# A change to a kernel

A Trainium2 kernel in raw Bass. Each change is traced through the code before it is run; then its result is given, and at the end why.

## The inputs

From the reference program:

~~~python
kernel_name = 'mk_adj_preln_d1_adj_r2_b6136f'
_drawn_inputs = setup_inputs
def setup_inputs(seed: int=0):
    np.random.seed(seed)
    _w = jnp.asarray
    def _rec_inputs():
        import jax
        import jax.numpy as jnp
        _gk = jax.random.key(seed)
        x = 0.0002141 + 1 * jax.random.normal(jax.random.fold_in(_gk, 1), (8192, 64), jnp.float32)
        _w = (1.0 + jnp.arange(8192, dtype=jnp.float32)) ** (-0.5)
        _w = _w / _w.mean()
        _pij = jnp.clip(0.000976562 * _w[:, None] * _w[None, :], 0.0, 1.0)
        _a = jax.random.uniform(jax.random.fold_in(_gk, 2), (8192, 8192)) < _pij
        _a = jnp.logical_or(_a, jnp.eye(8192, dtype=bool))
        _af = _a.astype(jnp.float32)
        _af = _af * jax.random.uniform(jax.random.fold_in(_gk, 3), (8192, 8192), jnp.float32, 0.05, 1)
        adj = _af
        return (x, adj)
    x, adj = _rec_inputs()
    def _L0_gnn_setup():
        import jax, jax.numpy as jnp
        import numpy as np
        N, D = (6144, 64)
        def _ggc(x, adj, W, wih, whh, bih, bhh):
            m = adj @ (x @ W)
            gi = m @ wih.T + bih
            gh = x @ whh.T + bhh
            i_r, i_z, i_n = jnp.split(gi, 3, axis=-1)
            h_r, h_z, h_n = jnp.split(gh, 3, axis=-1)
            r = jax.nn.sigmoid(i_r + h_r)
            z = jax.nn.sigmoid(i_z + h_z)
            n = jnp.tanh(i_n + r * h_n)
            return (1.0 - z) * n + z * x
        key = jax.random.key(seed)
        ks = jax.random.split(key, 8)
        s = 1.0 / np.sqrt(D)
        return {'x': jax.random.normal(ks[0], (N, D), jnp.float32), 'adj': jax.random.uniform(ks[1], (N, N), jnp.float32), 'W1': jax.random.normal(ks[2], (D, D), jnp.float32) * s, 'wih1': jax.random.normal(ks[3], (3 * D, D), jnp.float32) * s, 'whh1': jax.random.normal(ks[4], (3 * D, D), jnp.float32) * s, 'bih1': jnp.zeros((3 * D,), jnp.float32), 'bhh1': jnp.zeros((3 * D,), jnp.float32), 'W2': jax.random.normal(ks[5], (D, D), jnp.float32) * s, 'wih2': jax.random.normal(ks[6], (3 * D, D), jnp.float32) * s, 'whh2': jax.random.normal(ks[7], (3 * D, D), jnp.float32) * s, 'bih2': jnp.zeros((3 * D,), jnp.float32), 'bhh2': jnp.zeros((3 * D,), jnp.float32)}
    _L0_gnn_all = _L0_gnn_setup()
    _L0_gnn_in = {k: v for k, v in _L0_gnn_all.items() if k in ('W1', 'wih1', 'whh1', 'bih1', 'bhh1', 'W2', 'wih2', 'whh2', 'bih2', 'bhh2')}
    del _L0_gnn_all
    return {'x': x, 'adj': adj, 'L0_gnn_W1': _L0_gnn_in['W1'], 'L0_gnn_wih1': _L0_gnn_in['wih1'], 'L0_gnn_whh1': _L0_gnn_in['whh1'], 'L0_gnn_bih1': _L0_gnn_in['bih1'], 'L0_gnn_bhh1': _L0_gnn_in['bhh1'], 'L0_gnn_W2': _L0_gnn_in['W2'], 'L0_gnn_wih2': _L0_gnn_in['wih2'], 'L0_gnn_whh2': _L0_gnn_in['whh2'], 'L0_gnn_bih2': _L0_gnn_in['bih2'], 'L0_gnn_bhh2': _L0_gnn_in['bhh2']}
def setup_inputs(seed=0):
    import zlib
    import numpy as np
    out = dict(_drawn_inputs(seed))
    spreads = {'L0_gnn_bih1': (0.0, 0.328),
     'L0_gnn_bhh1': (0.0, 0.573),
     'L0_gnn_bih2': (0.0, 0.33),
     'L0_gnn_bhh2': (0.0, 0.543)}
    factors = {}
    for name, (base, spread) in spreads.items():
        noise = np.random.default_rng([zlib.crc32(name.encode()), seed]).standard_normal(out[name].shape)
        drawn = base * np.exp(spread * noise) if base else spread * noise
        out[name] = jnp.asarray(drawn.astype(out[name].dtype))
    for name, factor in factors.items():
        out[name] = (out[name] * factor).astype(out[name].dtype)
    return out
~~~

## The kernel

This version passes the check below. Parts that the changes do not touch are left out, as marked.

~~~python
import concourse.bass as bass
from concourse import mybir
from contextlib import ExitStack
def adjacency_gru_two_layers(nc: bass.Bass, adj: bass.AP, x: bass.AP, consts: bass.AP, out: bass.AP):
    fp32, bf16 = mybir.dt.float32, mybir.dt.bfloat16
    ALU, ACT, AX = mybir.AluOpType, mybir.ActivationFunctionType, mybir.AxisListType
    N, D = 8192, 64
    P = 128
    BLK = 512
    NB = N // BLK
    C = BLK // P
    FAR = NB - 2
    RING = FAR // 2
    STAGES = 2
    TILES = NB * NB
    EARLY = RING
    LAG = EARLY + 2
    TURNS = NB // 2
    HALF = NB * C // 2
    PIECES = [(0, 1), (1, 4), (4, 8), (8, 12), (12, 16)]
    EPS = 1e-5
    Y2, Y1 = slice(0, D), slice(D, 2 * D)
    LO, HI = slice(0, D), slice(D, 2 * D)
    WG = [slice(0, 256), slice(256, 512)]
    BIAS = [slice(512, 768), slice(768, 1024)]
    BHH = [slice(1024, 1152), slice(1152, 1280)]
    W = [slice(1280, 1344), slice(1344, 1408)]
    IDENT = slice(1408, 1536)
    ctx = ExitStack()
    with ctx:
        def sb(name, shape, dt=fp32):
            return ctx.enter_context(nc.sbuf_tensor(name, shape, dt))
        def pb(name, shape):
            return ctx.enter_context(nc.psum_tensor(name, shape, fp32))
        def sem(name):
            return ctx.enter_context(nc.semaphore(name))
        cst = sb("cst", [P, 1536])
        eps = sb("eps", [P, 1])
        zeros = sb("zeros", [P, BLK], bf16)
        y = sb("y", [P, NB, C, 2 * D])
        feat = sb("feat", [P, NB, BLK])
        h_tok = sb("h_tok", [P, NB * C, D])
        ring = sb("ring", [P, RING, C, BLK])
        near = sb("near", [P, 2, C, BLK])
        diag = sb("diag", [P, C, BLK])
        stage = sb("stage", [P, STAGES, C, 2 * D])
        early_stage = sb("early_stage", [P, STAGES, C, D])
# ... lines 48 to 56 left out
        h_mix = sb("h_mix", [P, C, D])
        h_new = sb("h_new", [P, C, D])
        hT_pair = sb("hT_pair", [P, 2, C // 2, P])
        y2_new = sb("y2_new", [P, C, D])
        ln_stat = sb("ln_stat", [P, 3, NB * C])
        x_out = near.rearrange("p s c (k d) -> p (s c k) d", d=D)
        ln_sq = [buf.rearrange("p c (k d) -> p (c k) d", d=D) for buf in (diag[:, :, :], near[:, 1])]
        acc_low = pb("acc_low", [P, BLK])
        acc_up = pb("acc_up", [P, BLK])
        acc_a = pb("acc_a", [P, BLK])
        acc_b = pb("acc_b", [P, BLK])
        g_ps = pb("g_ps", [P, C, 256])
        acc_early = g_ps[:, 0:2, :].rearrange("p c n -> p (c n)")
        t_ps = pb("t_ps", [P, BLK])
        y_ps = pb("y_ps", [P, BLK])
        def t_part(bank):
            return bank[:, 0:2 * P].rearrange("p (k n) -> p k n", n=P)
        def y_parts(t_bank, y_bank):
            return (y_bank[:, 0:2 * D].rearrange("p (k d) -> p k d", d=D),
                    t_bank[:, 2 * P:2 * P + 2 * D].rearrange("p (k d) -> p k d", d=D))
        turn_banks = ((acc_low, acc_up), (acc_b, acc_a))
        t_banks, y_banks = (t_ps, acc_low, acc_a), (y_ps, acc_up, acc_b)
        consts_in = sem("consts_in")
        x_in = [sem(f"x_in{k}") for k in range(len(PIECES))]
        zeros_set = sem("zeros_set")
        eps_set = sem("eps_set")
        x_squared = sem("x_squared")
        x_centred = sem("x_centred")
        squares_summed = sem("squares_summed")
        std_ready = sem("std_ready")
        h0_ready = sem("h0_ready")
        h0_transposed = sem("h0_transposed")
        h0T_copied = sem("h0T_copied")
        even_kept = sem("even_kept")
        odd_kept = sem("odd_kept")
        y1_multiplied = sem("y1_multiplied")
        y1_copied = sem("y1_copied")
        ring_in = [sem(f"ring_in{k}") for k in range(RING)]
        early_in = [sem(f"early_in{k}") for k in range(RING)]
        early_stage_ready = sem("early_stage_ready")
        early_done = sem("early_done")
# ... lines 98 to 101 left out
        stage_ready = sem("stage_ready")
        tile_done = sem("tile_done")
        up_read = sem("up_read")
        low_read = sem("low_read")
# ... lines 106 to 108 left out
        cat_h = sem("cat_h")
# ... lines 110 to 133 left out
        pool_passed = sem("pool_passed")
# ... lines 135 to 137 left out
        def again_stage(q):
            return early_stage[:, 0] if q == RING - 1 else stage[:, q % STAGES, :, Y2]
        def chunks_of(row, odd):
            return row.rearrange("p (k o n) -> p k o n", o=2, n=P)[:, :, odd, :]
        def within(v, low, high):
            if isinstance(v, int):
                return v
            return nc.s_assert_within(v, low, high, skip_runtime_bounds_check_because="the branch taken bounds it")
        def since_lag(t):
            return within((t - LAG) & (NB - 1), 0, NB - 1 - LAG)
        @block.sync
        def _(sp):
            for k, (b0, b1) in enumerate(PIECES):
                sp.dma_start(h_tok[:, b0 * C:b1 * C, :], x[:, b0 * C:b1 * C, :]).then_inc(x_in[k], 16)
                if k == 1:
                    sp.dma_start(cst[:, :], consts).then_inc(consts_in, 16)
            for q in range(RING):
                sp.dma_start(ring[:, q], adj[0, q]).then_inc(ring_in[q], 16)
            def load_held(t):
                slot = sp.snap(t & 1)
                sp.wait_ge(held_read, t + 1)
                sp.sem_inc(sp_passed, 1)
                sp.dma_start(near[:, slot], adj[t, NB - 1]).then_inc(near_in, 16)
                sp.dma_start(diag[:, :, :], adj[t, NB - 2]).then_inc(diag_in, 16)
            with sp.Fori(0, NB) as t:
                with sp.If(t < LAG):
                    for n in range(FAR):
                        if n == RING:
                            load_held(t)
                        sp.wait_ge(tile_done, NB * t + n + 1)
                        sp.sem_inc(sp_passed, 1)
                        row = t if n < RING else sp.snap(within(t + 1, 1, LAG))
                        sp.dma_start(ring[:, n % RING], adj[row, (n + RING) % FAR]).then_inc(ring_in[n % RING], 16)
                with sp.Else():
                    early_row = sp.snap(since_lag(t))
                    for n in range(3 * RING):
                        if n == 2 * RING:
                            load_held(t)
                        if n < RING or (n - RING) % 2 == 0:
                            q = n if n < RING else RING + (n - RING) // 2
                            sp.wait_ge(tile_done, NB * t + q + 1)
                        else:
                            sp.wait_ge(early_done, EARLY * early_row + (n - RING) // 2 + 2)
                        sp.sem_inc(sp_passed, 1)
                        k = n % RING
                        if n < 2 * RING:
                            if n % 2 == 0:
                                sp.dma_start(ring[:, k], adj[t, RING + n // 2]).then_inc(ring_in[k], 16)
                            else:
                                sp.dma_start(ring[:, k], adj[early_row, n // 2]).then_inc(early_in[n // 2], 16)
                        else:
                            with sp.If(t < NB - 1):
                                sp.dma_start(ring[:, k], adj[within(t + 1, LAG, NB - 1), k]).then_inc(ring_in[k], 16)
                            with sp.Else():
                                sp.dma_start(ring[:, k], adj[0, EARLY + k]).then_inc(ring_in[k], 16)
            with sp.Fori(0, TURNS - 1) as j:
                for q in range(RING):
                    sp.wait_ge(tile_done, TILES + RING * j + q + 1)
                    sp.sem_inc(sp_passed, 1)
                    with sp.If(j < 1):
                        if q == 0:
                            sp.dma_start(x_out[:, HALF:, :], x[:, HALF:, :]).then_inc(high_x_in, 16)
                        if q == 4:
                            sp.dma_start(x_out[:, :HALF, :], x[:, :HALF, :]).then_inc(low_x_in, 16)
                    with sp.If(j > q - 1):
                        row_a = sp.snap(within(FAR - 1 - j, TURNS - 1, NB - 1))
                        sp.dma_start(ring[:, q], adj[row_a, q]).then_inc(ring_in[q], 16)
                    with sp.Else():
                        row_b = sp.snap(within(j + 1, 1, TURNS - 2))
                        col = sp.snap(within(RING - 1 + q - j, 0, FAR - 1))
                        sp.dma_start(ring[:, q], adj[row_b, col]).then_inc(ring_in[q], 16)
        @block.gpsimd
        def _(pool):
            def stage_first(s, t, need):
                b = s % STAGES
                if s == NB - 2:
                    g, split = t + 1, NB - 1
                elif s == NB - 1:
                    g, split = t, None
                else:
                    g, split = t + 2 + s, NB - 2 - s
                if split is None or isinstance(t, int):
                    g = g if isinstance(g, int) else pool.snap(g)
                    need()
                    pool.tensor_copy(stage[:, b, :, Y1], y[:, g, :, Y1]).then_inc(stage_ready, 1)
                    return
                with pool.If(t < split):
                    gu = pool.snap(within(g, 0, NB - 1))
                    need()
                    pool.tensor_copy(stage[:, b, :, Y1], y[:, gu, :, Y1]).then_inc(stage_ready, 1)
                with pool.Else():
                    gl = pool.snap(within(g - NB, 0, NB - 1))
                    need()
                    pool.tensor_copy(stage[:, b, :, :], y[:, gl, :, :]).then_inc(stage_ready, 1)
            def stage_early(p, t):
                turn = pool.snap(since_lag(t))
                g = pool.snap(within(t - EARLY + p, 2, NB - 1))
                pool.wait_ge(early_done, EARLY * turn + max(p - STAGES + 1, 0) + 1)
                pool.sem_inc(pool_passed, 1)
                pool.tensor_copy(early_stage[:, p % STAGES, :, :], y[:, g, :, Y2]).then_inc(early_stage_ready, 1)
            def stage_again(q, j):
                with pool.If(j > q):
                    g = pool.snap(within(NB - j + q, LAG, NB - 1))
                    pool.tensor_copy(again_stage(q), y[:, g, :, Y2]).then_inc(stage_ready, 1)
                with pool.Else():
                    pool.tensor_copy(again_stage(q), y[:, q + LAG, :, Y2]).then_inc(stage_ready, 1)
            def keep_h(row, count):
                at = pool.snap(row * C) if not isinstance(row, int) else row * C
                pool.wait_ge(hT_ready, count)
                pool.sem_inc(pool_passed, 1)
                pool.tensor_copy(chunks_of(feat[LO, row], 0), hT_pair[LO, 0])
                pool.tensor_copy(h_tok[:, bass.ds(at, C), :], h_new[:, :, :]).then_inc(h_kept, 1)
            def cat_hidden(row, count):
                pool.wait_ge(gates_done, count + 1)
                pool.sem_inc(pool_passed, 1)
                pool.tensor_copy(cat[LO, :], feat[LO, row]).then_inc(cat_h, 1)
            for s in from_one["pool"]:
                pool.sem_inc(s, 1)
            pool.memset(eps[:, :], EPS).then_inc(eps_set, 1)
            pool.memset(zeros[:, :], 0.0).then_inc(zeros_set, 1)
            for b in range(NB):
                pool.wait_ge(h0T_copied, b + 1)
                pool.tensor_copy(chunks_of(feat[LO, b], 0), hT_pair[LO, b % 2]).then_inc(even_kept, 1)
            pool.wait_ge(y1_copied, 2 * NB)
            for s in range(STAGES):
                stage_first(s, 0, lambda: None)
            with pool.Fori(0, NB) as t:
                for s in range(NB):
                    n = s + STAGES
                    done = pool.snap(NB * t + s + 1)
                    def need():
                        pool.wait_ge(tile_done, done)
                        pool.sem_inc(pool_passed, 1)
                    if n == FAR - 1:
                        pool.wait_ge(y2_ready, 2 * t + 1)
                        pool.sem_inc(pool_passed, 1)
                    if n < NB:
                        stage_first(n, t, need)
                    else:
                        with pool.If(t < NB - 1):
                            stage_first(n - NB, within(t + 1, 1, NB - 1), need)
                    if RING - 1 <= s < FAR - 1:
                        with pool.If(t >= LAG):
                            stage_early(s - (RING - 1), t)
                    if s == FAR - 4:
                        with pool.If(t >= 1):
                            keep_h(pool.snap(within(t - 1, 0, NB - 2)), t)
                    if s == FAR - 2:
                        cat_hidden(t, t)
            pool.wait_ge(tile_done, TILES)
            for q in range(STAGES):
                pool.tensor_copy(again_stage(q), y[:, q + LAG, :, Y2]).then_inc(stage_ready, 1)
            with pool.Fori(0, TURNS) as j:
                for q in range(RING):
                    if q == RING - 1 - STAGES:
                        pool.wait_ge(y2_ready, 2 * NB + 1)
                    pool.wait_ge(tile_done, TILES + RING * j + q + 1)
                    pool.sem_inc(pool_passed, 1)
                    if q + STAGES < RING:
# ... lines 297 to 311 left out
        def _(pe):
            def halves(acc, st, cols, tile, first=False):
                for c in range(C):
                    half = (LO, HI)[c % 2]
                    last = pe.matmul(acc[half, :], st[:, c, cols], tile[:, c, :], start=first and c < 2, stop=True,
                                     skip_group_check=True)
                return last
            def full(acc, st, tile):
                for c in range(C):
                    last = pe.matmul(acc[:, :], st[:, c, :], tile[:, c, :], start=False, stop=True,
                                     skip_group_check=True)
                return last
            def clear(acc):
                pe.matmul(acc[:, :], zeros[:, 0:P], zeros[:, :], start=True, stop=True)
            def gate_products(layer, count):
                pe.wait_ge(cat_h, count)
                pe.wait_ge(cat_m, count)
                for c in range(C):
                    last = pe.matmul(g_ps[:, c, :], cat[:, c * P:(c + 1) * P], cst[:, WG[layer]], start=True,
                                     stop=True)
                last.then_inc(gates_done, 1)
            def transposes(bank, pairs):
                for k in range(C // 2):
                    last = pe.transpose(t_part(bank)[:, k, :], pairs(k), cst[:, IDENT])
                return last
            def y_products(t_bank, y_bank, hT, w):
                for k in range(C // 2):
                    for rows, to in zip((LO, HI), y_parts(t_bank, y_bank)):
                        last = pe.matmul(to[:, k, :], hT[rows, k, :], cst[rows, w], start=True, stop=True)
                return last
            def transpose_h(count):
                pe.wait_ge(h_new_ready, count)
                transposes(t_ps, lambda k: h_new[:, 2 * k:2 * k + 2, :].rearrange("p c d -> p (c d)"))\
                    .then_inc(hT_done, 1)
            def new_y2(count):
                pe.wait_ge(hT_ready, count)
                y_products(t_ps, y_ps, hT_pair[:, 0], W[1]).then_inc(y2_done, 1)
            def held_diag(count):
                pe.wait_ge(y2_new_ready, 2 * count)
                halves(acc_b, y2_new, slice(0, D), diag, first=True).then_inc(diag_m2_done, 1)
            def held_near(parity):
                halves(acc_a, y2_new, slice(0, D), near[:, parity], first=True).then_inc(near_m2_done, 1)
            for s in from_one["pe"]:
                pe.sem_inc(s, 1)
            pe.wait_ge(consts_in, 16)
            def transpose_h0(b):
                piece = [b0 for b0, _ in PIECES if b0 <= b]
                pe.wait_ge(h0_ready, len(piece))
                at = b * C
                transposes(t_banks[b % 3], lambda k: h_tok[:, at + 2 * k:at + 2 * k + 2, :].rearrange("p c d -> p (c d)"))\
                    .then_inc(h0_transposed, 1)
            transpose_h0(0)
            transpose_h0(1)
            for b in range(NB):
                pe.wait_ge(h0T_copied, b + 1)
                y_products(t_banks[b % 3], y_banks[b % 3], hT_pair[:, b % 2], W[0]).then_inc(y1_multiplied, 1)
                if b + 2 < NB:
                    if b >= 1:
                        pe.wait_ge(y1_copied, 2 * b)
                    transpose_h0(b + 2)
            pe.wait_ge(zeros_set, 1)
            pe.wait_ge(y1_copied, 2 * NB)
            def held_work(q, t, parity, layer_count):
                if q == 0:
                    gate_products(0, layer_count)
                elif q == 4:
                    transpose_h(layer_count)
                elif q == 5:
                    new_y2(layer_count)
                elif q == 6:
                    held_diag(layer_count)
            with pe.Fori(0, NB // 2) as u:
                for parity in range(2):
                    t = pe.snap(2 * u + parity)
                    pe.wait_ge(up_read, t + 1)
                    clear(acc_up)
                    pe.wait_ge(low_read, t + 1)
                    clear(acc_low)
                    def far_tile(q, k, uses, uppers=True):
                        st, slot = stage[:, q % STAGES], ring[:, k]
                        pe.wait_ge(stage_ready, NB * t + q + 1)
                        pe.wait_ge(ring_in[k], 16 * uses)
                        if not uppers:
                            full(acc_low, st, slot).then_inc(tile_done, 1)
                            return
                        with pe.If(t < NB - 2 - q):
                            halves(acc_up, st, Y1, slot).then_inc(tile_done, 1)
                        with pe.Else():
                            full(acc_low, st, slot).then_inc(tile_done, 1)
                    for q in range(RING):
                        far_tile(q, q, 2 * t + 1)
                        if q in (0, 4, 5, 6):
                            if parity:
                                held_work(q, t, parity, t)
                            else:
                                with pe.If(u >= 1):
                                    held_work(q, t, parity, t)
                        if q == 6:
                            with pe.If(u >= 1):
                                held_near(parity)
                    with pe.If(t < LAG):
                        for q in range(RING, FAR):
                            far_tile(q, q - RING, 2 * t + 2)
                    with pe.Else():
                        turn = pe.snap(since_lag(t))
                        for m in range(2 * RING):
                            k = m % RING
                            if m % 2 == 0:
                                far_tile(RING + m // 2, k, 2 * t + 2, uppers=False)
                            else:
                                pe.wait_ge(early_stage_ready, EARLY * turn + m // 2 + 1)
                                pe.wait_ge(early_in[m // 2], 16 * turn + 16)
                                halves(acc_early, early_stage[:, (m // 2) % STAGES], slice(0, D), ring[:, k],
                                       first=m == 1).then_inc(early_done, 1)
                    pe.wait_ge(stage_ready, NB * t + NB - 1)
                    pe.wait_ge(near_in, 16 * t + 16)
                    with pe.If(t < NB - 1):
                        halves(acc_up, stage[:, 0], Y1, near[:, parity]).then_inc(tile_done, 1)
                    with pe.Else():
                        full(acc_low, stage[:, 0], near[:, parity]).then_inc(tile_done, 1)
                    pe.wait_ge(stage_ready, NB * t + NB)
                    pe.wait_ge(diag_in, 16 * t + 16)
                    pe.wait_ge(held_read, t + 1)
                    halves(acc_a, stage[:, 1], Y1, diag, first=True).then_inc(tile_done, 1)
            pe.wait_ge(up_read, NB + 1)
            clear(acc_up)
            pe.wait_ge(low_read, NB + 1)
            clear(acc_low)
            with pe.Fori(0, TURNS // 2) as u:
                for parity in range(2):
                    j = pe.snap(2 * u + parity)
                    bank_a, bank_b = turn_banks[parity]
                    for q in range(RING):
                        pe.wait_ge(stage_ready, TILES + RING * j + q + 1)
                        pe.wait_ge(ring_in[q], 16 * (2 * NB + 1 + j))
                        with pe.If(j > q):
                            halves(bank_a, again_stage(q), slice(0, D), ring[:, q]).then_inc(tile_done, 1)
                        with pe.Else():
                            halves(bank_b, again_stage(q), slice(0, D), ring[:, q]).then_inc(tile_done, 1)
                        if q in (1, 4):
                            if parity:
# ... lines 453 to 468 left out
                        if q == RING - 2:
                            pe.wait_ge(held_read, NB + 1)
                            pe.wait_ge(low_read, NB + j + 1)
                            clear(turn_banks[1 - parity][0])
                            pe.wait_ge(up_read, NB + j + 1)
                            clear(turn_banks[1 - parity][1])
            gate_products(1, NB + 2 * TURNS)
        @block.scalar
        def _(act):
            def copy_h0T(b):
                act.wait_ge(h0_transposed, b + 1)
                if b >= 2:
                    act.wait_ge(even_kept, b - 1)
                    act.wait_ge(odd_kept, b - 1)
                act.activation(hT_pair[:, b % 2], t_part(t_banks[b % 3]), ACT.Copy).then_inc(h0T_copied, 1)
            def copy_y1(b):
                act.wait_ge(y1_multiplied, b + 1)
                for odd, part in enumerate(y_parts(t_banks[b % 3], y_banks[b % 3])):
                    act.activation(y[:, b, odd::2, Y1], part, ACT.Copy).then_inc(y1_copied, 1)
            act.wait_ge(eps_set, 1)
            for k, (b0, b1) in enumerate(PIECES):
                part, sq = slice(b0 * C, b1 * C), ln_sq[k % 2]
                act.wait_ge(x_centred, k + 1)
                act.activation(sq[:, 0:(b1 - b0) * C, :], h_tok[:, part, :], ACT.Square).then_inc(x_squared, 1)
                act.wait_ge(squares_summed, k + 1)
                act.activation(ln_stat[:, 2, part], ln_stat[:, 2, part], ACT.Sqrt, bias=eps[:, :], scale=1.0 / D)\
                    .then_inc(std_ready, 1)
                if k >= 1:
                    for b in range(*PIECES[k - 1]):
                        copy_h0T(b)
                        if b >= 1:
                            copy_y1(b - 1)
            for b in range(*PIECES[-1]):
                copy_h0T(b)
                copy_y1(b - 1)
            copy_y1(NB - 1)
            def gate_functions(count):
                act.wait_ge(gates_ready, count)
                act.activation(rz[:, :, :], gates[:, :, 0:2 * D], ACT.Sigmoid).then_inc(rz_ready, 1)
                act.wait_ge(n_pre_ready, count)
                act.activation(n_gate[:, :, :], n_pre[:, :, :], ACT.Tanh).then_inc(n_ready, 1)
            with act.Fori(0, NB) as t:
                with act.If(t >= LAG):
                    act.wait_ge(early_done, EARLY * act.snap(since_lag(t)) + EARLY + 1)
                    act.activation(m_early_up[HI, :], acc_early[LO, :], ACT.Copy).then_inc(early_moved, 1)
                act.wait_ge(tile_done, NB * t + NB - 1)
                act.activation(m_up[HI, :], acc_up[LO, :], ACT.Copy).then_inc(up_moved, 1)
                act.activation(feat[HI, t], acc_low[LO, :], ACT.Copy).then_inc(low_moved, 1)
                act.wait_ge(tile_done, NB * t + NB)
                act.activation(m_diag_up[HI, :], acc_a[LO, :], ACT.Copy).then_inc(diag_moved, 1)
                gate_functions(t + 1)
                act.wait_ge(h_kept, t + 1)
                act.wait_ge(hT_done, t + 1)
                act.activation(hT_pair[:, 0], t_part(t_ps), ACT.Copy).then_inc(hT_ready, 1)
                act.wait_ge(diag_m2_done, t + 1)
                act.activation(m_up[HI, :], acc_b[LO, :], ACT.Copy).then_inc(diag_m2_moved, 1)
                with act.If(t >= 1):
                    act.wait_ge(near_m2_done, t)
                    act.activation(m_diag_up[HI, :], acc_a[LO, :], ACT.Copy).then_inc(near_m2_moved, 1)
            def finish_row(row, count, order):
                at = row * C if isinstance(row, int) else act.snap(row * C)
                gate_functions(count)
                act.wait_ge(out_ready, order + 1)
                act.dma_start(out[:, bass.ds(at, C), :], x_out[:, bass.ds(at, C), :]).then_inc(out_written, 16)
            act.wait_ge(held_read, NB + 1)
            finish_row(NB - 1, NB + 1, 0)
            with act.Fori(0, TURNS // 2) as u:
                for parity in range(2):
                    j = act.snap(2 * u + parity)
                    bank_a, bank_b = turn_banks[parity]
                    act.wait_ge(tile_done, TILES + RING * j + RING)
                    act.activation(m_up[HI, :], bank_a[LO, :], ACT.Copy).then_inc(low_moved, 1)
                    act.activation(m_diag_up[HI, :], bank_b[LO, :], ACT.Copy).then_inc(up_moved, 1)
                    finish_row(act.snap(within(FAR - j, TURNS - 1, FAR)), NB + 2 + 2 * j, 2 * j + 1)
                    if parity:
# ... lines 544 to 549 left out
        def _(dve):
            class Chain:
                n = 0
            def step(ins):
                Chain.n += 1
                ins.then_inc(dve_step, 1)
                dve.wait_ge(dve_step, Chain.n)
            def new_chain():
                Chain.n = 0
                dve.sem_clear(dve_step)
            for s in from_one["dve"]:
                dve.sem_inc(s, 1)
            def keep_odd(b):
                dve.wait_ge(h0T_copied, b + 1)
                dve.tensor_copy(chunks_of(feat[LO, b], 1), hT_pair[HI, b % 2]).then_inc(odd_kept, 1)
            for k, (b0, b1) in enumerate(PIECES):
                n, rows = (b1 - b0) * C, slice(b0 * C, b1 * C)
                part = h_tok[:, rows, :]
                mean, rstd, var = (ln_stat[:, r, rows] for r in range(3))
                dve.wait_ge(x_in[k], 16)
                step(dve.tensor_reduce(mean, part, AX.X, ALU.add))
                step(dve.tensor_scalar(mean, mean, 1.0 / D, None, ALU.mult))
                dve.tensor_tensor(part, part, mean.unsqueeze(2).to_broadcast([P, n, D]), ALU.subtract)\
                    .then_inc(x_centred, 1)
                if k >= 2:
                    for b in range(*PIECES[k - 2]):
                        keep_odd(b)
                dve.wait_ge(x_squared, k + 1)
                dve.tensor_reduce(var, ln_sq[k % 2][:, 0:n, :], AX.X, ALU.add).then_inc(squares_summed, 1)
                dve.wait_ge(std_ready, k + 1)
                step(dve.reciprocal(rstd, var))
                dve.scalar_tensor_tensor(out=part, in0=part, scalar=0.0,
                                         in1=rstd.unsqueeze(2).to_broadcast([P, n, D]),
                                         op0=ALU.max, op1=ALU.mult).then_inc(h0_ready, 1)
            for piece in PIECES[-2:]:
                for b in range(*piece):
                    keep_odd(b)
            dve.wait_ge(consts_in, 16)
            for layer in range(2):
                rz_bias = cst[:, BIAS[layer].start:BIAS[layer].start + 2 * D]
                step(dve.tensor_tensor(rz_bias, rz_bias, cst[:, BHH[layer]], ALU.add))
            def new_state(layer, row, count):
                at = row * C if isinstance(row, int) else dve.snap(row * C)
# ... lines 593 to 605 left out
            def add_held(acc, up, moved, count, row):
                dve.wait_ge(moved, count)
                step(dve.tensor_tensor(m_sum[HI, :], acc[HI, :], up[HI, :], ALU.add))
                return dve.tensor_tensor(feat[HI, row], m_sum[HI, :], feat[HI, row], ALU.add)
# ... lines 610 to 648 left out
            def finish_row(row, count):
                at = row * C if isinstance(row, int) else dve.snap(row * C)
                dve.wait_ge(cat_m, count)
                new_state(1, row, count)
                x_row = x_out[:, bass.ds(at, C), :]
                dve.wait_ge(high_x_in, 16)
                if not isinstance(row, int):
                    dve.wait_ge(low_x_in, 16)
                dve.scalar_tensor_tensor(out=x_row, in0=h_mix[:, :, :], scalar=0.0, in1=x_row, op0=ALU.max,
                                         op1=ALU.add).then_inc(out_ready, 1)
# ... lines 659 to 666 left out
                    def finish_row_b():
                        dve.tensor_tensor(cat[HI, :], m_sum[HI, :], feat[HI, j], ALU.add).then_inc(cat_m, 1)
                        finish_row(j, NB + 3 + 2 * j)
# ... lines 670 to 685 left out
def kernel(**inputs):
# ... lines 687 to 689 left out
    N, D, P, BLK = 8192, 64, 128, 512
    NB, C = N // BLK, BLK // P
# ... lines 692 to 702 left out
        at = 256 * layer
# ... lines 704 to 707 left out
        at = 512 + 256 * layer
# ... lines 709 to 711 left out
        for half in (slice(0, D), slice(D, P)):
# ... lines 713 to 716 left out
    args = [nc.dram_tensor(k, v.shape, mybir.dt.from_np(v.dtype), kind="ExternalInput").ap() for k, v in arrays.items()]
    args.append(nc.dram_tensor("out_tok", (P, NB * C, D), mybir.dt.float32, kind="ExternalOutput").ap())
# ... lines 719 to 722 left out
~~~

## The check

Each version is built for the chip and then run in the instruction-level simulator with its race detector on. The run must end, and the outputs must be finite and agree with the reference within bounds. A version can fail by a data race, a semaphore race, a deadlock, NaN or inf, wrong values, a read of memory that it has not written, or a refusal by the build. The simulator fills memory that was never written with NaN and refuses most reads of bytes that still belong to an earlier tile.

## Change 1, to the kernel above

~~~diff
--- before.py
+++ after.py
@@ -17,7 +17,8 @@
     LAG = EARLY + 2
     TURNS = NB // 2
     HALF = NB * C // 2
-    PIECES = [(0, 1), (1, 4), (4, 8), (8, 12), (12, 16)]
+    PIECES = [(2, 3), (3, 5), (5, 8), (8, 12), (12, 16), (0, 2)]
+    ORDER = [b for piece in PIECES for b in range(*piece)]
     EPS = 1e-5
     Y2, Y1 = slice(0, D), slice(D, 2 * D)
     LO, HI = slice(0, D), slice(D, 2 * D)
@@ -60,7 +61,7 @@
         y2_new = sb("y2_new", [P, C, D])
         ln_stat = sb("ln_stat", [P, 3, NB * C])
         x_out = near.rearrange("p s c (k d) -> p (s c k) d", d=D)
-        ln_sq = [buf.rearrange("p c (k d) -> p (c k) d", d=D) for buf in (diag[:, :, :], near[:, 1])]
+        ln_sq = [near[:, 1, half:half + C // 2].rearrange("p c (k d) -> p (c k) d", d=D) for half in (0, C // 2)]
         acc_low = pb("acc_low", [P, BLK])
         acc_up = pb("acc_up", [P, BLK])
         acc_a = pb("acc_a", [P, BLK])
@@ -75,7 +76,8 @@
             return (y_bank[:, 0:2 * D].rearrange("p (k d) -> p k d", d=D),
                     t_bank[:, 2 * P:2 * P + 2 * D].rearrange("p (k d) -> p k d", d=D))
         turn_banks = ((acc_low, acc_up), (acc_b, acc_a))
-        t_banks, y_banks = (t_ps, acc_low, acc_a), (y_ps, acc_up, acc_b)
+        t_banks = (t_ps, g_ps[:, 0:2, :].rearrange("p c n -> p (c n)"), acc_a)
+        y_banks = (y_ps, g_ps[:, 2:4, :].rearrange("p c n -> p (c n)"), acc_b)
         consts_in = sem("consts_in")
         x_in = [sem(f"x_in{k}") for k in range(len(PIECES))]
         zeros_set = sem("zeros_set")
@@ -208,27 +210,34 @@
                         sp.dma_start(ring[:, q], adj[row_b, col]).then_inc(ring_in[q], 16)
         @block.gpsimd
         def _(pool):
-            def stage_first(s, t, need):
+            def stage_first(s, t, done):
                 b = s % STAGES
                 if s == NB - 2:
                     g, split = t + 1, NB - 1
                 elif s == NB - 1:
-                    g, split = t, None
+                    g, split = t, NB
                 else:
                     g, split = t + 2 + s, NB - 2 - s
-                if split is None or isinstance(t, int):
-                    g = g if isinstance(g, int) else pool.snap(g)
-                    need()
-                    pool.tensor_copy(stage[:, b, :, Y1], y[:, g, :, Y1]).then_inc(stage_ready, 1)
-                    return
-                with pool.If(t < split):
+                def need():
+                    pool.wait_ge(tile_done, done)
+                    pool.sem_inc(pool_passed, 1)
+                def y1():
                     gu = pool.snap(within(g, 0, NB - 1))
                     need()
                     pool.tensor_copy(stage[:, b, :, Y1], y[:, gu, :, Y1]).then_inc(stage_ready, 1)
-                with pool.Else():
+                def both():
                     gl = pool.snap(within(g - NB, 0, NB - 1))
                     need()
                     pool.tensor_copy(stage[:, b, :, :], y[:, gl, :, :]).then_inc(stage_ready, 1)
+                if split == NB:
+                    y1()
+                elif split == 1:
+                    both()
+                else:
+                    with pool.If(t < split):
+                        y1()
+                    with pool.Else():
+                        both()
             def stage_early(p, t):
                 turn = pool.snap(since_lag(t))
                 g = pool.snap(within(t - EARLY + p, 2, NB - 1))
@@ -255,33 +264,36 @@
                 pool.sem_inc(s, 1)
             pool.memset(eps[:, :], EPS).then_inc(eps_set, 1)
             pool.memset(zeros[:, :], 0.0).then_inc(zeros_set, 1)
-            for b in range(NB):
-                pool.wait_ge(h0T_copied, b + 1)
-                pool.tensor_copy(chunks_of(feat[LO, b], 0), hT_pair[LO, b % 2]).then_inc(even_kept, 1)
+            for i, b in enumerate(ORDER):
+                pool.wait_ge(h0T_copied, i + 1)
+                pool.tensor_copy(chunks_of(feat[LO, b], 0), hT_pair[LO, i % 2]).then_inc(even_kept, 1)
             pool.wait_ge(y1_copied, 2 * NB)
-            for s in range(STAGES):
-                stage_first(s, 0, lambda: None)
-            with pool.Fori(0, NB) as t:
+            pool.sem_inc(stage_ready, FAR)
+            for b in range(STAGES):
+                pool.tensor_copy(stage[:, b, :, Y1], y[:, 1 - b, :, Y1]).then_inc(stage_ready, 1)
+            pool.wait_ge(even_kept, NB)
+            pool.wait_ge(odd_kept, NB)
+            cat_hidden(0, 0)
+            for b in range(STAGES):
+                pool.wait_ge(tile_done, FAR + b + 1)
+                pool.tensor_copy(stage[:, b, :, Y1], y[:, 3 + b, :, Y1]).then_inc(stage_ready, 1)
+            with pool.Fori(1, NB) as t:
                 for s in range(NB):
                     n = s + STAGES
                     done = pool.snap(NB * t + s + 1)
-                    def need():
-                        pool.wait_ge(tile_done, done)
-                        pool.sem_inc(pool_passed, 1)
                     if n == FAR - 1:
                         pool.wait_ge(y2_ready, 2 * t + 1)
                         pool.sem_inc(pool_passed, 1)
                     if n < NB:
-                        stage_first(n, t, need)
+                        stage_first(n, t, done)
                     else:
                         with pool.If(t < NB - 1):
-                            stage_first(n - NB, within(t + 1, 1, NB - 1), need)
+                            stage_first(n - NB, within(t + 1, 1, NB - 1), done)
                     if RING - 1 <= s < FAR - 1:
                         with pool.If(t >= LAG):
                             stage_early(s - (RING - 1), t)
                     if s == FAR - 4:
-                        with pool.If(t >= 1):
-                            keep_h(pool.snap(within(t - 1, 0, NB - 2)), t)
+                        keep_h(pool.snap(within(t - 1, 0, NB - 2)), t)
                     if s == FAR - 2:
                         cat_hidden(t, t)
             pool.wait_ge(tile_done, TILES)
@@ -353,40 +365,33 @@
                 halves(acc_a, y2_new, slice(0, D), near[:, parity], first=True).then_inc(near_m2_done, 1)
             for s in from_one["pe"]:
                 pe.sem_inc(s, 1)
+            def transpose_h0(i):
+                b = ORDER[i]
+                pe.wait_ge(h0_ready, 1 + [b0 <= b < b1 for b0, b1 in PIECES].index(True))
+                transposes(t_banks[i % 3],
+                           lambda k: h_tok[:, b * C + 2 * k:b * C + 2 * k + 2, :].rearrange("p c d -> p (c d)"))\
+                    .then_inc(h0_transposed, 1)
+            pe.wait_ge(zeros_set, 1)
+            clear(acc_up)
+            clear(acc_low)
             pe.wait_ge(consts_in, 16)
-            def transpose_h0(b):
-                piece = [b0 for b0, _ in PIECES if b0 <= b]
-                pe.wait_ge(h0_ready, len(piece))
-                at = b * C
-                transposes(t_banks[b % 3], lambda k: h_tok[:, at + 2 * k:at + 2 * k + 2, :].rearrange("p c d -> p (c d)"))\
-                    .then_inc(h0_transposed, 1)
             transpose_h0(0)
             transpose_h0(1)
-            for b in range(NB):
-                pe.wait_ge(h0T_copied, b + 1)
-                y_products(t_banks[b % 3], y_banks[b % 3], hT_pair[:, b % 2], W[0]).then_inc(y1_multiplied, 1)
-                if b + 2 < NB:
-                    if b >= 1:
-                        pe.wait_ge(y1_copied, 2 * b)
-                    transpose_h0(b + 2)
-            pe.wait_ge(zeros_set, 1)
+            for i in range(NB):
+                pe.wait_ge(h0T_copied, i + 1)
+                y_products(t_banks[i % 3], y_banks[i % 3], hT_pair[:, i % 2], W[0]).then_inc(y1_multiplied, 1)
+                if i >= 1:
+                    pe.wait_ge(y1_copied, 2 * i)
+                if i + 2 < NB:
+                    transpose_h0(i + 2)
+                if 1 <= i <= FAR:
+                    q = i - 1
+                    pe.wait_ge(ring_in[q % RING], 16 * (q // RING + 1))
+                    halves(acc_up, y[:, ORDER[q]], Y1, ring[:, q % RING]).then_inc(tile_done, 1)
             pe.wait_ge(y1_copied, 2 * NB)
-            def held_work(q, t, parity, layer_count):
-                if q == 0:
-                    gate_products(0, layer_count)
-                elif q == 4:
-                    transpose_h(layer_count)
-                elif q == 5:
-                    new_y2(layer_count)
-                elif q == 6:
-                    held_diag(layer_count)
             with pe.Fori(0, NB // 2) as u:
                 for parity in range(2):
                     t = pe.snap(2 * u + parity)
-                    pe.wait_ge(up_read, t + 1)
-                    clear(acc_up)
-                    pe.wait_ge(low_read, t + 1)
-                    clear(acc_low)
                     def far_tile(q, k, uses, uppers=True):
                         st, slot = stage[:, q % STAGES], ring[:, k]
                         pe.wait_ge(stage_ready, NB * t + q + 1)
@@ -398,31 +403,42 @@
                             halves(acc_up, st, Y1, slot).then_inc(tile_done, 1)
                         with pe.Else():
                             full(acc_low, st, slot).then_inc(tile_done, 1)
-                    for q in range(RING):
-                        far_tile(q, q, 2 * t + 1)
-                        if q in (0, 4, 5, 6):
-                            if parity:
-                                held_work(q, t, parity, t)
-                            else:
+                    def far_tiles():
+                        pe.wait_ge(up_read, t + 1)
+                        clear(acc_up)
+                        pe.wait_ge(low_read, t + 1)
+                        clear(acc_low)
+                        for q in range(RING):
+                            far_tile(q, q, 2 * t + 1)
+                            if q == 0:
+                                gate_products(0, t)
+                            elif q == 4:
+                                transpose_h(t)
+                            elif q == 5:
+                                new_y2(t)
+                            elif q == 6:
+                                held_diag(t)
                                 with pe.If(u >= 1):
-                                    held_work(q, t, parity, t)
-                        if q == 6:
-                            with pe.If(u >= 1):
-                                held_near(parity)
-                    with pe.If(t < LAG):
-                        for q in range(RING, FAR):
-                            far_tile(q, q - RING, 2 * t + 2)
-                    with pe.Else():
-                        turn = pe.snap(since_lag(t))
-                        for m in range(2 * RING):
-                            k = m % RING
-                            if m % 2 == 0:
-                                far_tile(RING + m // 2, k, 2 * t + 2, uppers=False)
-                            else:
-                                pe.wait_ge(early_stage_ready, EARLY * turn + m // 2 + 1)
-                                pe.wait_ge(early_in[m // 2], 16 * turn + 16)
-                                halves(acc_early, early_stage[:, (m // 2) % STAGES], slice(0, D), ring[:, k],
-                                       first=m == 1).then_inc(early_done, 1)
+                                    held_near(parity)
+                        with pe.If(t < LAG):
+                            for q in range(RING, FAR):
+                                far_tile(q, q - RING, 2 * t + 2)
+                        with pe.Else():
+                            turn = pe.snap(since_lag(t))
+                            for m in range(2 * RING):
+                                k = m % RING
+                                if m % 2 == 0:
+                                    far_tile(RING + m // 2, k, 2 * t + 2, uppers=False)
+                                else:
+                                    pe.wait_ge(early_stage_ready, EARLY * turn + m // 2 + 1)
+                                    pe.wait_ge(early_in[m // 2], 16 * turn + 16)
+                                    halves(acc_early, early_stage[:, (m // 2) % STAGES], slice(0, D), ring[:, k],
+                                           first=m == 1).then_inc(early_done, 1)
+                    if parity:
+                        far_tiles()
+                    else:
+                        with pe.If(u >= 1):
+                            far_tiles()
                     pe.wait_ge(stage_ready, NB * t + NB - 1)
                     pe.wait_ge(near_in, 16 * t + 16)
                     with pe.If(t < NB - 1):
@@ -475,32 +491,32 @@
             gate_products(1, NB + 2 * TURNS)
         @block.scalar
         def _(act):
-            def copy_h0T(b):
-                act.wait_ge(h0_transposed, b + 1)
-                if b >= 2:
-                    act.wait_ge(even_kept, b - 1)
-                    act.wait_ge(odd_kept, b - 1)
-                act.activation(hT_pair[:, b % 2], t_part(t_banks[b % 3]), ACT.Copy).then_inc(h0T_copied, 1)
-            def copy_y1(b):
-                act.wait_ge(y1_multiplied, b + 1)
-                for odd, part in enumerate(y_parts(t_banks[b % 3], y_banks[b % 3])):
-                    act.activation(y[:, b, odd::2, Y1], part, ACT.Copy).then_inc(y1_copied, 1)
+            def copy_h0T(i):
+                act.wait_ge(h0_transposed, i + 1)
+                if i >= 2:
+                    act.wait_ge(even_kept, i - 1)
+                    act.wait_ge(odd_kept, i - 1)
+                act.activation(hT_pair[:, i % 2], t_part(t_banks[i % 3]), ACT.Copy).then_inc(h0T_copied, 1)
+            def copy_y1(i):
+                act.wait_ge(y1_multiplied, i + 1)
+                for odd, part in enumerate(y_parts(t_banks[i % 3], y_banks[i % 3])):
+                    act.activation(y[:, ORDER[i], odd::2, Y1], part, ACT.Copy).then_inc(y1_copied, 1)
             act.wait_ge(eps_set, 1)
-            for k, (b0, b1) in enumerate(PIECES):
-                part, sq = slice(b0 * C, b1 * C), ln_sq[k % 2]
-                act.wait_ge(x_centred, k + 1)
-                act.activation(sq[:, 0:(b1 - b0) * C, :], h_tok[:, part, :], ACT.Square).then_inc(x_squared, 1)
-                act.wait_ge(squares_summed, k + 1)
-                act.activation(ln_stat[:, 2, part], ln_stat[:, 2, part], ACT.Sqrt, bias=eps[:, :], scale=1.0 / D)\
-                    .then_inc(std_ready, 1)
+            copied = 0
+            for k, (b0, b1) in enumerate(PIECES + [PIECES[-1]]):
+                if k < len(PIECES):
+                    part, sq = slice(b0 * C, b1 * C), ln_sq[k % 2]
+                    act.wait_ge(x_centred, k + 1)
+                    act.activation(sq[:, 0:(b1 - b0) * C, :], h_tok[:, part, :], ACT.Square).then_inc(x_squared, 1)
+                    act.wait_ge(squares_summed, k + 1)
+                    act.activation(ln_stat[:, 2, part], ln_stat[:, 2, part], ACT.Sqrt, bias=eps[:, :], scale=1.0 / D)\
+                        .then_inc(std_ready, 1)
                 if k >= 1:
-                    for b in range(*PIECES[k - 1]):
-                        copy_h0T(b)
-                        if b >= 1:
-                            copy_y1(b - 1)
-            for b in range(*PIECES[-1]):
-                copy_h0T(b)
-                copy_y1(b - 1)
+                    for _ in range(*PIECES[k - 1]):
+                        copy_h0T(copied)
+                        if copied >= 1:
+                            copy_y1(copied - 1)
+                        copied += 1
             copy_y1(NB - 1)
             def gate_functions(count):
                 act.wait_ge(gates_ready, count)
@@ -559,9 +575,11 @@
                 dve.sem_clear(dve_step)
             for s in from_one["dve"]:
                 dve.sem_inc(s, 1)
-            def keep_odd(b):
-                dve.wait_ge(h0T_copied, b + 1)
-                dve.tensor_copy(chunks_of(feat[LO, b], 1), hT_pair[HI, b % 2]).then_inc(odd_kept, 1)
+            def keep_odd(piece):
+                for b in range(*piece):
+                    i = ORDER.index(b)
+                    dve.wait_ge(h0T_copied, i + 1)
+                    dve.tensor_copy(chunks_of(feat[LO, b], 1), hT_pair[HI, i % 2]).then_inc(odd_kept, 1)
             for k, (b0, b1) in enumerate(PIECES):
                 n, rows = (b1 - b0) * C, slice(b0 * C, b1 * C)
                 part = h_tok[:, rows, :]
@@ -572,8 +590,7 @@
                 dve.tensor_tensor(part, part, mean.unsqueeze(2).to_broadcast([P, n, D]), ALU.subtract)\
                     .then_inc(x_centred, 1)
                 if k >= 2:
-                    for b in range(*PIECES[k - 2]):
-                        keep_odd(b)
+                    keep_odd(PIECES[k - 2])
                 dve.wait_ge(x_squared, k + 1)
                 dve.tensor_reduce(var, ln_sq[k % 2][:, 0:n, :], AX.X, ALU.add).then_inc(squares_summed, 1)
                 dve.wait_ge(std_ready, k + 1)
@@ -581,9 +598,8 @@
                 dve.scalar_tensor_tensor(out=part, in0=part, scalar=0.0,
                                          in1=rstd.unsqueeze(2).to_broadcast([P, n, D]),
                                          op0=ALU.max, op1=ALU.mult).then_inc(h0_ready, 1)
-            for piece in PIECES[-2:]:
-                for b in range(*piece):
-                    keep_odd(b)
+            keep_odd(PIECES[-2])
+            keep_odd(PIECES[-1])
             dve.wait_ge(consts_in, 16)
             for layer in range(2):
                 rz_bias = cst[:, BIAS[layer].start:BIAS[layer].start + 2 * D]
~~~

### Trace

1. The hunks, in the order of the diff.
 - Constants: `PIECES` becomes (2,3),(3,5),(5,8),(8,12),(12,16),(0,2). `ORDER` = 2..15,0,1.
 - `ln_sq`: two halves of `near[:, 1]`; `diag` is dropped.
 - `t_banks`/`y_banks`: entry 1 moves from `acc_low`/`acc_up` to the two halves of `g_ps`.
 - Pool: `stage_first` is rewritten; row 0 staging is peeled and `stage_ready` gets +14; `cat_hidden(0, 0)` runs early; the loop runs from 1.
 - PE: `acc_up` and `acc_low` are cleared first, row 0's far tiles run inside the h0 loop, and `far_tiles()` is skipped at t=0.
 - ACT: the h0 loop is indexed by i, with one extra trip.
 - DVE: `keep_odd` takes a piece and indexes by `ORDER`.

2. Does the square scratch fit? `near[:, 1, half:half + 2]` is [P,2,512], which becomes [P,16,64]. The largest pieces are 4 blocks × C=4 = 16 rows, and (5,8) needs 12. Square k reuses half k%2, whose reader was reduce k-2. ACT has already passed `squares_summed` ≥ k by then, so the halves are safe.

3. `tile_done` now reaches 7 in the middle of the layer norm. Can `load_held(0)` then overwrite scratch? At t=0 it writes `near[:, slot]` with slot 0, and `diag`. Neither holds squares any more. `near[:, 1]` is loaded at t=1 after `held_read` ≥ 2 and `tile_done` ≥ 23. PE reaches 23 only after `y1_copied` ≥ 32, which follows every LN read. With the moved scratch, the load at t=0 touches no squares.

4. PSUM. `g_ps` [P,4,256] fp32 is 4 KiB, or two banks. `[:, 0:2]` and `[:, 2:4]` are one 512-word bank each, the first being the view `acc_early` already uses. `t_part` takes columns 0:256, and `y_parts` takes 256:384 of the t bank and 0:128 of the y bank; all fit. `acc_up` now holds an open accumulation while starts occur elsewhere. The Trainium skill's PSUM page says that a `first_mm` clears bits only in its own bank and quadrants. The h0 banks are `t_ps`, `y_ps`, `g_ps` (two), `acc_a` and `acc_b`, so none is `acc_up` or `acc_low`. The sums survive.

5. Bank reuse in the h0 loop. `transpose_h0(i + 2)` writes the bank of i-1 after `pe.wait_ge(y1_copied, 2 * i)`, which covers copies 0..i-1. Products i write after `h0T_copied` ≥ i+1, so ACT is off that bank. `hT_pair[:, i % 2]` is overwritten after `h0_transposed` ≥ i+1. Transpose i is issued behind products i-2, and PE matmuls complete in order. The pool and DVE readers are covered by `even_kept`/`odd_kept` ≥ i-1.

6. Which pieces are waited for? `ORDER[0]`=2 gives index 0, so `h0_ready` ≥ 1. `ORDER[1]`=3 gives 2, `ORDER[3]`=5 gives 3, `ORDER[6]`=8 gives 4, `ORDER[10]`=12 gives 5, and `ORDER[14]`=0 gives 6. These match the DVE's increments, one per piece.

7. Can ACT, DVE and PE lock?
 - k=1: ACT copies i=0. DVE k=2 then keeps i=0.
 - k=2: ACT copies i=1,2. i=2 needs `odd_kept` ≥ 1 (given) and transpose 2, which PE issues at i=0 with `h0_ready` ≥ 2.
 - k=3: ACT copies i=3,4,5. i=5 needs `odd_kept` ≥ 4. DVE at k=4 publishes `x_centred` and then keeps i=3 with `h0T_copied` ≥ 4, so it is met. Transpose 6 needs `h0_ready` ≥ 4, finished through `std_ready` 4, which precedes ACT's copies.
 - k=4: i=6..9; i=9 needs `odd_kept` ≥ 8, met by DVE at k=5.
 - k=5: i=10..13; i=12 and 13 need 11 and 12, met by `keep_odd(PIECES[-2])`.
 - k=6: i=14,15, then `copy_y1(15)`. The total is 1+2+3+4+4+2=16.
 PE at i=15 waits `y1_copied` ≥ 30. ACT's `copy_y1(14)` needs only `y1_multiplied` ≥ 15. No cycle appears.

8. Row 0's tiles. At i, q=i-1 and the operand is `y[:, ORDER[q]]`. The old row 0 staged g=2+q, and `ORDER[q]`=2+q for q=0..13. The wait `y1_copied` ≥ 2i covers copy q. At q=0 `ring_in[0]` ≥ 16; at q=7 ≥ 32, which SP issues after `tile_done` ≥ 1; at q=13 `ring_in[6]` ≥ 32, issued after 7. The bound `1 <= i <= FAR` gives exactly 14 increments. SP's later waits 8..14 then load adj[1, 0..6], and t=1 expects 16·3=48. The counts meet. ACT writes block `ORDER[i]` of `y` while PE reads block `ORDER[i-1]`, so they are disjoint.

9. PE waits removed at t=0: `up_read` ≥ 1, `low_read` ≥ 1, and `stage_ready` 1..14. `acc_up` and `acc_low` now have no user before the clears, and `zeros_set` covers `zeros`. Nothing stale is left for those waits to guard. At t=1 both reads must be ≥ 2, as before.

10. Peeled pool staging. `sem_inc(stage_ready, FAR)` makes 14. Copy b=0 stages y[1] for 15 and b=1 stages y[0] for 16. The old formulas gave s=14 → g=1 in slot 0 and s=15 → g=0 in slot 1, so they agree. PE waits 15 and 16. Next, `tile_done` ≥ 15 frees slot 0 for y[3] and ≥ 16 frees slot 1 for y[4]. For t=1 g=t+2+s gives 3 and 4. These are `stage_ready` 17 and 18, and at t=1 PE waits 17 first. Could wait 15 be met by the wrong increment? The +14 is issued before either copy, and the pool queue is FIFO, with each slot covering the same partitions.

11. `stage_first` for t ≥ 1. s=13 has split 1, always `both()`, with gl=t-1. s=15 has split 16, always `y1()` with g=t. s=14 goes to `both` at t=15 with gl=0. s=0 and 1 for t+1 keep splits 14 and 13. All agree with the old branches in their ranges.

12. `cat_hidden(0, 0)` early. It reads `feat[LO, 0]`, whose even part is the pool's and odd part the DVE's. `even_kept` ≥ 16 and `odd_kept` ≥ 16 precede it. Could it block before row 0 finishes? It needs `gates_done` ≥ 1. The old t=0 call needed the same value before any `gate_products`, so it must come from the initial increments of `from_one`, whose list is left out. `cat_h` still becomes 1 for t=1.

13. Is `pool_passed` a count somebody waits on? Row 0 used to add 18 and now adds 1. No printed line waits on it, and lines are left out in DVE and elsewhere. Nothing printed fails on this, so only a residual risk remains.

14. PE loop at t=0: it skips `far_tiles`, then adds the near tile into `acc_up` (`tile_done` 15) and the diag tile into `acc_a` with first=True (16). `acc_a` had been an h0 bank, and ACT's last read is closed by `y1_copied` ≥ 32. `held_diag` and its companions run for all t ≥ 1, and `held_near` keeps u ≥ 1. The old code had the same condition for both parities. `gate_products` overwrites `g_ps` at t=1, after the same wait.

15. `hT_pair[:, 0]` is first rewritten by ACT after `hT_done` ≥ 1, which depends on `cat_h` from the pool, behind its sixteen keeps. The DVE's keeps precede its own gate work. Both readers are done.

16. Weighing: the riskiest new access is PE's direct read of `y[:, ORDER[q]]` during ACT's copying, closed by `pe.wait_ge(y1_copied, 2 * i)`. Next is the early `diag`/`near` load, which after the scratch move touches no squares. The unseen `pool_passed` users and the increment by 14 are the doubts. The forecast is a pass.

Verdict before the run: it passes the check (chance of passing: 84 in 100).

### Result

The version passed the check.

## Why change 1 passed

A near version failed with a data race:

~~~text
RaceCondition: Single-core race (core 0)
READ(feat) without proper synchronization with prior op WRITE(feat) which is DVE instruction #51, but this READ is only synchronized with DVE instructions through #50.
Prior Instruction I-3581 : DVE TensorCopy wait:S[h0T_copied]>=15 out=[dt.float32@feat_set+128:[[8192, 64], [256, 2], [1, 128]]] in=[dt.float32@hT_pair_set+32768:[[512, 64], [1, 256]]]  update:S[odd_kept]++1
Current Instruction I-778 :  PL TensorCopy out=[dt.float32@cat_set:[[512, 64], [1, 512]]] in=[dt.float32@feat_set:[[8192, 64], [1, 512]]]  update:S[cat_h]++1
~~~

From that version to this one:

~~~diff
--- before.py
+++ after.py
@@ -272,4 +272,6 @@
             for b in range(STAGES):
                 pool.tensor_copy(stage[:, b, :, Y1], y[:, 1 - b, :, Y1]).then_inc(stage_ready, 1)
+            pool.wait_ge(even_kept, NB)
+            pool.wait_ge(odd_kept, NB)
             cat_hidden(0, 0)
             for b in range(STAGES):
~~~

The easiest place to break is the early `cat_hidden(0, 0)`. It copies `feat[LO, 0]` to `cat`, and the odd chunks of that block are written by the DVE in `keep_odd`. `ORDER` puts block 0 at i=14, so its odd copy waits for `h0T_copied` ≥ 15, as the message prints. ACT's waits `act.wait_ge(odd_kept, i - 1)` end at i=15 with 14, one short of the fifteenth keep. The Pool's wait on `y1_copied`, which ACT raises, does not cover it either, so no other printed wait before the call orders that write.

The near version lacks the two waits. Its message pairs exactly this write (DVE #51, `update:S[odd_kept]++1`) with the Pool read, synchronised only through #50. `pool.wait_ge(odd_kept, NB)` closes it. The even chunks are the Pool's own and are covered by `pool.wait_ge(even_kept, NB)`; the message does not speak of them.

In the kernel before the change block 0 came first. ACT waited for `odd_kept` ≥ 1 at b=2 before it raised `h0T_copied` to 3, and the Pool waited on that. Reordering the blocks removed this protection. The rule, that a read needs a wait covering the other engine's write, comes from the message and the Trainium skill's architecture page.

The remaining new accesses also count out: `y1_copied` ≥ 2i covers the direct read of `y`, and the squares moved out of `diag`.

On a chip. No chip run of this version is shown, and a pass in the simulator leaves that open.

The trace in hindsight. The forecast was right. Step 12 decided it: it names the DVE as writer of the odd part and `odd_kept` ≥ 16 as the wait before `cat_hidden(0, 0)`. Step 16 ranks the direct read of `y` as riskiest instead; the near run shows that the `feat` read was a place that did break. Step 12 infers the initial `gates_done` increment from the left-out `from_one` list. Step 13 leaves the uses of `pool_passed` (18 increments in row 0 before, 1 now) to left-out lines. The pass settles both doubts, and that of the increment by 14, for the simulator only.

To carry over. When a change reorders the blocks of a setup loop and moves a consumer earlier, find the last-written block and check that a wait covers each engine's final write to it; waits that trail by two iterations leave the last blocks uncovered.
